# A change to a kernel

A Trainium2 kernel in raw Bass. Each change is traced through the code before it is run; then its result is given, and at the end why.

## The inputs

The reference program's inputs, by name, type and shape:

~~~text
x: float32 [32, 32, 256]
itok_B_0_7: int32 [32]
fside_8xS_0: float32 [8, 32]
itok_B_1_198: int32 [32]
L0_cond_weights: float32 [8, 32, 32]
L0_attn_Wq: float32 [256, 256]
L0_attn_Wkv: float32 [256, 128]
L0_attn_Wo: float32 [256, 256]
L0_attn_bo: float32 [256]
L0_cond2_weights: float32 [200, 32, 32]
L0_ffn_w_gate: float32 [1024, 256]
L0_ffn_w_up: float32 [1024, 256]
L0_ffn_w_down: float32 [256, 1024]
~~~

## The kernel

This version passes the check below.

~~~python
from contextlib import ExitStack
import numpy as np
import concourse.bass as bass
from concourse import mybir
F32 = mybir.dt.float32
F32R = mybir.dt.float32r
I32 = mybir.dt.int32
ALU = mybir.AluOpType
ACT = mybir.ActivationFunctionType
AX_X = mybir.AxisListType.X
P = 128
B, T, C = 32, 32, 256
H, KVH = 16, 4
HD = C // H
REP = H // KVH
NSUBJ, NCOND = 8, 200
HID = 1024
GB = P // T
NG = B // GB
CG = 2
NCH = NG // CG
CB = CG * GB
CT = CG * P
KT = C // P
RH = REP // 2
MT = HID // P
GRING = 4
LAG = 2
MASKED = -1.0e38
def tables():
    p = np.arange(P)
    ident = np.eye(P, dtype=np.float32)
    start = 2.0 ** (-2.0 ** (-(np.log2(H) - 3.0)))
    slopes = np.array([start ** (i + 1) for i in range(H)], np.float32)
    g, t = (p // T)[:, None, None, None], (p % T)[:, None, None, None]
    r2, j, s = np.arange(2)[:, None, None], np.arange(RH)[:, None], np.arange(T)
    slope = slopes[(2 * j + r2) * KVH + g]
    alibi = np.where(s <= t, slope * (s - t).astype(np.float32), np.float32(MASKED))
    alibi = np.broadcast_to(alibi, (P, 2, RH, T)).reshape(P, P).astype(np.float32)
    head = (((p // HD) % KVH)[:, None] == np.arange(KVH)).astype(np.float32)
    batch = ((p // T)[:, None] == np.arange(GB)).astype(np.float32)
    number = p[:, None].astype(np.float32)
    return np.ascontiguousarray(np.concatenate([ident, alibi, head, batch, number], axis=1))
NTAB = 2 * P + KVH + GB + 1
def adaln_attn_ffn(nc, x, index, subject_row, side, table, w_cond, w_cond2, w_qkv, w_o, b_o, w_ffn, out):
    ctx = ExitStack()
    with ctx:
        def sb(name, shape, dt=F32):
            return ctx.enter_context(nc.sbuf_tensor(name, shape, dt))
        def bank(name):
            return ctx.enter_context(nc.psum_tensor(name, [P, 512], F32))
        def sem(name):
            return ctx.enter_context(nc.semaphore(name))
        tab = sb("tab", [P, NTAB])
        ident = tab[:, 0:P]
        alibi = tab[:, P:2 * P]
        head_mask = tab[:, 2 * P:2 * P + KVH]
        batch_mask = tab[:, 2 * P + KVH:2 * P + KVH + GB]
        number_of_p = tab[:, 2 * P + KVH + GB:NTAB]
        idx_in = sb("idx_in", [P, 2 * NG + 1], I32)
        idx = sb("idx", [P, 2 * NG], I32)
        subj = sb("subj", [NSUBJ, B], I32)
        side_sb = sb("side_sb", [NSUBJ, T])
        onehot = sb("onehot", [NSUBJ, B])
        side_of = sb("side_of", [NSUBJ, B, T])
        ones = sb("ones", [NSUBJ, P])
        bias_bc = sb("bias_bc", [P, B * T])
        wc1 = sb("wc1", [P, NG, T])
        wc2 = sb("wc2", [P, NG, T])
        w1bd = sb("w1bd", [P, NG, GB, T])
        w2bd = sb("w2bd", [P, NG, GB, T])
        wqkv_sb = sb("wqkv_sb", [P, KT, 2 * C])
        wo_sb = sb("wo_sb", [P, KT, C])
        bo_sb = sb("bo_sb", [P, C])
        wf = sb("wf", [P, MT, 3 * C])
        wf_hi = sb("wf_hi", [P, MT, 3 * C], F32R)
        wf_lo = sb("wf_lo", [P, MT, 3 * C], F32R)
        x_sb = sb("x_sb", [P, NG, C])
        xb = sb("xb", [P, NG, C])
        x1 = sb("x1", [P, NG, C])
        yT = sb("yT", [P, 2, KT, CT])
        qz = sb("qz", [P, 2, CB, 2, RH, T])
        kbd = sb("kbd", [P, 2, CB, KVH, T])
        vbdT = sb("vbdT", [P, 2, CB, KVH, T])
        vbd = sb("vbd", [P, 2, CB, P])
        sc = sb("sc", [P, 2, CB, P])
        mx = sb("mx", [P, 2, CB * REP])
        sm = sb("sm", [P, 2, CB * REP])
        rs = sb("rs", [P, 2, CB * REP])
        pT = sb("pT", [P, 2, CB, P])
        aT = sb("aT", [P, 2, RH, CB, T])
        z_hi = sb("z_hi", [P, 2, KT, CT], F32R)
        z_lo = sb("z_lo", [P, 2, KT, CT], F32R)
        th = sb("th", [P, 2, CT])
        silu2 = sb("silu2", [P, 2, CT])
        gated = sb("gated", [P, GRING, CT])
        g_hi = sb("g_hi", [P, GRING, CT], F32R)
        g_lo = sb("g_lo", [P, GRING, CT], F32R)
        out_sb = sb("out_sb", [P, 2, CG, C])
        bank_yz = bank("bank_yz")
        bank_qo = bank("bank_qo")
        bank_kv = bank("bank_kv")
        bank_sp = [bank("bank_sp0"), bank("bank_sp1")]
        bank_gu = [bank("bank_gu0"), bank("bank_gu1")]
        bank_dn = bank("bank_dn")
        ld_idx, ld_tab, ld_subj, ld_side = sem("ld_idx"), sem("ld_tab"), sem("ld_subj"), sem("ld_side")
        ld_x0, ld_x, ld_wqkv = sem("ld_x0"), sem("ld_x"), sem("ld_wqkv")
        ld_wo, ld_bo = sem("ld_wo"), sem("ld_bo")
        ld_wf = [sem(f"ld_wf{m}") for m in range(MT)]
        got_w1 = [sem(f"got_w1_{c}") for c in range(NCH)]
        got_w2 = [sem(f"got_w2_{c}") for c in range(NCH)]
        stored = [sem(f"stored{n}") for n in range(2)]
        pe_bias, pe_y, pe_q, pe_kv = sem("pe_bias"), sem("pe_y"), sem("pe_q"), sem("pe_kv")
        pe_s, pe_vt, pe_pv = sem("pe_s"), sem("pe_vt"), sem("pe_pv")
        pe_wo, pe_z, pe_gu, pe_dn = sem("pe_wo"), sem("pe_z"), sem("pe_gu"), sem("pe_dn")
        idx_ready, onehot_ready, side_ready = sem("idx_ready"), sem("onehot_ready"), sem("side_ready")
        ones_ready, bias_ready = sem("ones_ready"), sem("bias_ready")
        w1_ready, w2_ready, y_ready = sem("w1_ready"), sem("w2_ready"), sem("y_ready")
        kbd_ready, vbdT_ready = sem("kbd_ready"), sem("vbdT_ready")
        s_turned, s_biased, max_ready = sem("s_turned"), sem("s_biased"), sem("max_ready")
        sum_ready, recip_ready, pT_ready = sem("sum_ready"), sem("recip_ready"), sem("pT_ready")
        x1_ready, zlo_ready, silu_ready, gated_ready = (
            sem("x1_ready"), sem("zlo_ready"), sem("silu_ready"), sem("gated_ready"))
        out_ready = sem("out_ready")
        q_ready, v_ready, exp_ready, a_ready = sem("q_ready"), sem("v_ready"), sem("exp_ready"), sem("a_ready")
        zhi_ready, tanh_ready, ghi_ready, whi_ready = (
            sem("zhi_ready"), sem("tanh_ready"), sem("ghi_ready"), sem("whi_ready"))
        qz_zeroed, xb_ready, shifted, normed = sem("qz_zeroed"), sem("xb_ready"), sem("shifted"), sem("normed")
        glo_ready, wlo_ready = sem("glo_ready"), sem("wlo_ready")
        BIAS_PARTS = [(slice(0, CT), bank_sp[0]), (slice(CT, 2 * CT), bank_gu[0]), (slice(2 * CT, 4 * CT), bank_gu[1])]
        x_rows = x.rearrange("(g p) f -> p g f", p=P)
        out_rows = out.rearrange("(g p) f -> p g f", p=P)
        block = ctx.enter_context(nc.Block())
        @block.sync
        def _(sp):
            sp.dma_start(idx_in[:], index).then_inc(ld_idx, 16)
            sp.dma_start(x_sb[:, 0:CG, :], x_rows[:, 0:CG, :]).then_inc(ld_x0, 16)
            sp.dma_start(tab[:], table).then_inc(ld_tab, 16)
            sp.dma_start(subj[:], subject_row).then_inc(ld_subj, 16)
            sp.dma_start(side_sb[:], side).then_inc(ld_side, 16)
            sp.dma_start(wqkv_sb[:], w_qkv).then_inc(ld_wqkv, 16)
            sp.wait_ge(got_w1[0], 16 * CG)
            for m in range(2):
                sp.dma_start(wf[:, m, :], w_ffn[:, m, :]).then_inc(ld_wf[m], 16)
            sp.dma_start(x_sb[:, CG:NG, :], x_rows[:, CG:NG, :]).then_inc(ld_x, 16)
            sp.dma_start(bo_sb[:], b_o).then_inc(ld_bo, 16)
            sp.dma_start(wo_sb[:], w_o).then_inc(ld_wo, 16)
            for m in range(2, MT):
                sp.dma_start(wf[:, m, :], w_ffn[:, m, :]).then_inc(ld_wf[m], 16)
            for c in range(NCH):
                sp.wait_ge(out_ready, c + 1)
                sp.dma_start(out_rows[:, c * CG:(c + 1) * CG, :], out_sb[:, c % 2]).then_inc(stored[c % 2], 16)
            for n in range(2):
                sp.wait_ge(stored[n], 16 * NCH // 2)
        @block.gpsimd
        def _(pool):
            def gather(table_rows, dst, col, grp, done):
                pool.indirect_dma_start(
                    dst[:, grp, :], None, table_rows,
                    bass.IndirectOffsetOnAxis(ap=idx[:, col + grp:col + grp + 1], axis=0)).then_inc(done, 16)
            def gather1(c):
                for grp in range(c * CG, (c + 1) * CG):
                    gather(w_cond.rearrange("n c d -> (n c) d"), wc1, 0, grp, got_w1[c])
            def gather2(c):
                for grp in range(c * CG, (c + 1) * CG):
                    gather(w_cond2.rearrange("n c d -> (n c) d"), wc2, NG, grp, got_w2[c])
            def add_bo(c):
                pool.wait_ge(ld_x, 16)
                pool.wait_ge(ld_x0, 16)
                pool.wait_ge(ld_bo, 16)
                pool.tensor_tensor(xb[:, c * CG:(c + 1) * CG, :], x_sb[:, c * CG:(c + 1) * CG, :],
                                   bo_sb[:].unsqueeze(1).to_broadcast([P, CG, C]), ALU.add).then_inc(xb_ready, 1)
            def shift(c, k):
                n = c * CG + k
                pool.wait_ge(max_ready, n + 1)
                v = sc[:, c % 2, k * GB:(k + 1) * GB, :].rearrange("p b (r s) -> p (b r) s", s=T)
                m = mx[:, c % 2, k * GB * REP:(k + 1) * GB * REP]
                pool.tensor_tensor(v, v, m.unsqueeze(2).to_broadcast([P, GB * REP, T]),
                                   ALU.subtract).then_inc(shifted, 1)
            def norm(c, k):
                n = c * CG + k
                pool.wait_ge(recip_ready, n + 1)
                v = sc[:, c % 2, k * GB:(k + 1) * GB, :].rearrange("p b (r s) -> p (b r) s", s=T)
                m = rs[:, c % 2, k * GB * REP:(k + 1) * GB * REP]
                pool.tensor_tensor(v, v, m.unsqueeze(2).to_broadcast([P, GB * REP, T]),
                                   ALU.mult).then_inc(normed, 1)
            def low_gated(i):
                pool.wait_ge(ghi_ready, i + 1)
                pool.tensor_tensor(g_lo[:, i % GRING, :], gated[:, i % GRING, :],
                                   g_hi[:, i % GRING, :].bitcast(F32), ALU.subtract).then_inc(glo_ready, 1)
            pool.memset(qz[:].rearrange("p a b r j t -> p (a b r j t)"), 0.0).then_inc(qz_zeroed, 1)
            pool.wait_ge(idx_ready, 1)
            gather1(0)
            gather1(1)
            gather2(0)
            gather1(2)
            gather2(1)
            gather1(3)
            gather2(2)
            gather2(3)
            shift(0, 0)
            shift(0, 1)
            norm(0, 0)
            norm(0, 1)
            add_bo(0)
            for c in range(NCH):
                for m in range(MT):
                    low_gated(c * MT + m)
                    if c + 1 < NCH:
                        if m in (0, 1):
                            shift(c + 1, m)
                        if m in (2, 3):
                            norm(c + 1, m - 2)
                        if m == 4:
                            add_bo(c + 1)
        @block.scalar
        def _(act):
            def round_weights(m):
                act.wait_ge(ld_wf[m], 16)
                act.copy(wf_hi[:, m, :], wf[:, m, :]).then_inc(whi_ready, 1)
            def q_out(c):
                act.wait_ge(pe_q, c + 1)
                if c == 0:
                    act.wait_ge(qz_zeroed, 1)
                q = bank_qo[:].rearrange("p (j b t) -> p b j t", j=RH, b=CB)
                for r2 in range(2):
                    rows = slice(64 * r2, 64 * r2 + 64)
                    last = act.activation(qz[rows, c % 2, :, r2, :, :], q[rows], ACT.Copy, scale=HD ** -0.5)
                last.then_inc(q_ready, 1)
            def v_out(c, k):
                act.wait_ge(pe_vt, c * CG + k + 1)
                act.copy(vbd[:, c % 2, k * GB:(k + 1) * GB, :],
                         bank_kv[:].rearrange("p (b n) -> p b n", b=GB)).then_inc(v_ready, 1)
            def exp(c, k):
                act.wait_ge(shifted, c * CG + k + 1)
                v = sc[:, c % 2, k * GB:(k + 1) * GB, :]
                act.activation(v, v, ACT.Exp).then_inc(exp_ready, 1)
            def a_out(c, k):
                act.wait_ge(pe_pv, c * CG + k + 1)
                o = bank_sp[k][:].rearrange("p (b r j t) -> p r j b t", b=GB, r=2, j=RH)
                for r2 in range(2):
                    rows = slice(64 * r2, 64 * r2 + 64)
                    last = act.copy(aT[rows, c % 2, :, k * GB:(k + 1) * GB, :], o[rows, r2])
                last.then_inc(a_ready, 1)
            def z_out(c):
                act.wait_ge(pe_z, c + 1)
                act.copy(z_hi[:, c % 2], bank_yz[:].rearrange("p (f t) -> p f t", f=KT)).then_inc(zhi_ready, 1)
            def tanh(i):
                act.wait_ge(pe_gu, i + 1)
                act.activation(th[:, i % 2, :], bank_gu[i % 2][:, 0:CT], ACT.Tanh, scale=0.5).then_inc(tanh_ready, 1)
            def round_gated(i):
                act.wait_ge(gated_ready, i + 1)
                act.copy(g_hi[:, i % GRING, :], gated[:, i % GRING, :]).then_inc(ghi_ready, 1)
            round_weights(0)
            round_weights(1)
            q_out(0)
            v_out(0, 0)
            v_out(0, 1)
            round_weights(2)
            exp(0, 0)
            exp(0, 1)
            round_weights(3)
            round_weights(4)
            a_out(0, 0)
            a_out(0, 1)
            q_out(1)
            z_out(0)
            for m in range(5, MT):
                round_weights(m)
            for c in range(NCH):
                for m in range(MT):
                    i = c * MT + m
                    if c + 1 < NCH:
                        if m in (0, 1):
                            v_out(c + 1, m)
                        if m in (1, 2):
                            exp(c + 1, m - 1)
                        if m in (4, 5):
                            a_out(c + 1, m - 4)
                        if m == 7:
                            z_out(c + 1)
                    if c + 2 < NCH and m == 3:
                        q_out(c + 2)
                    tanh(i)
                    round_gated(i)
        @block.vector
        def _(dve):
            def block_diagonal(c, src, dst, got, done):
                dve.wait_ge(got[c], 16 * CG)
                g = slice(c * CG, (c + 1) * CG)
                dve.tensor_tensor(dst[:, g], src[:, g].unsqueeze(2).to_broadcast([P, CG, GB, T]),
                                  batch_mask.unsqueeze(1).unsqueeze(3).to_broadcast([P, CG, GB, T]),
                                  ALU.mult).then_inc(done, 1)
            def side_rows(n):
                cols = BIAS_PARTS[n][0]
                b = slice(cols.start // T, cols.stop // T)
                shape = [NSUBJ, b.stop - b.start, T]
                dve.wait_ge(onehot_ready, 1)
                dve.wait_ge(ld_side, 16)
                dve.tensor_tensor(side_of[:, b], onehot[:, b].unsqueeze(2).to_broadcast(shape),
                                  side_sb[:].unsqueeze(1).to_broadcast(shape), ALU.mult).then_inc(side_ready, 1)
            def bias_out(n):
                cols, bnk = BIAS_PARTS[n]
                dve.wait_ge(pe_bias, n + 1)
                dve.tensor_copy(bias_bc[:, cols], bnk[:, 0:cols.stop - cols.start]).then_inc(bias_ready, 1)
            def y_out(c):
                dve.wait_ge(pe_y, c + 1)
                dve.wait_ge(bias_ready, min(c, 2) + 1)
                dve.tensor_tensor(yT[:, c % 2], bank_yz[:].rearrange("p (f t) -> p f t", f=KT),
                                  bias_bc[:, c * CT:(c + 1) * CT].unsqueeze(1).to_broadcast([P, KT, CT]),
                                  ALU.add).then_inc(y_ready, 1)
            def head_blocks(c, n, dst, done):
                dve.wait_ge(pe_kv, c + 1)
                src = bank_kv[:, n * CT:(n + 1) * CT].rearrange("p (b t) -> p b t", b=CB)
                dve.tensor_tensor(dst[:, c % 2], src.unsqueeze(2).to_broadcast([P, CB, KVH, T]),
                                  head_mask.unsqueeze(1).unsqueeze(3).to_broadcast([P, CB, KVH, T]),
                                  ALU.mult).then_inc(done, 1)
            def k_out(c):
                head_blocks(c, 0, kbd, kbd_ready)
            def v_blocks(c):
                head_blocks(c, 1, vbdT, vbdT_ready)
            def low_weights(m):
                dve.wait_ge(whi_ready, m + 1)
                dve.tensor_tensor(wf_lo[:, m, :], wf[:, m, :], wf_hi[:, m, :].bitcast(F32),
                                  ALU.subtract).then_inc(wlo_ready, 1)
            def row_max(c, k):
                n = c * CG + k
                v = sc[:, c % 2, k * GB:(k + 1) * GB, :]
                dve.wait_ge(pe_s, n + 1)
                dve.transpose(v.rearrange("p b n -> p (b n)"), bank_sp[k][:]).then_inc(s_turned, 1)
                dve.wait_ge(s_turned, n + 1)
                dve.tensor_tensor(v, v, alibi.unsqueeze(1).to_broadcast([P, GB, P]), ALU.add).then_inc(s_biased, 1)
                dve.wait_ge(s_biased, n + 1)
                dve.tensor_reduce(mx[:, c % 2, k * GB * REP:(k + 1) * GB * REP],
                                  v.rearrange("p b (r s) -> p (b r) s", s=T), AX_X, ALU.max).then_inc(max_ready, 1)
            def row_sum(c, k):
                n = c * CG + k
                cols = slice(k * GB * REP, (k + 1) * GB * REP)
                dve.wait_ge(exp_ready, n + 1)
                dve.tensor_reduce(sm[:, c % 2, cols],
                                  sc[:, c % 2, k * GB:(k + 1) * GB, :].rearrange("p b (r s) -> p (b r) s", s=T),
                                  AX_X, ALU.add).then_inc(sum_ready, 1)
                dve.wait_ge(sum_ready, n + 1)
                dve.reciprocal(rs[:, c % 2, cols], sm[:, c % 2, cols]).then_inc(recip_ready, 1)
            def turn_probs(c, k):
                dve.wait_ge(normed, c * CG + k + 1)
                b = slice(k * GB, (k + 1) * GB)
                dve.transpose(pT[:, c % 2, b, :].rearrange("p b n -> p (b n)"),
                              sc[:, c % 2, b, :].rearrange("p b n -> p (b n)")).then_inc(pT_ready, 1)
            def x1_out(c):
                g = slice(c * CG, (c + 1) * CG)
                dve.wait_ge(pe_wo, c + 1)
                dve.wait_ge(xb_ready, c + 1)
                dve.tensor_tensor(x1[:, g], bank_qo[:].rearrange("p (g f) -> p g f", g=CG), xb[:, g],
                                  ALU.add).then_inc(x1_ready, 1)
            def z_low(c):
                dve.wait_ge(zhi_ready, c + 1)
                dve.tensor_tensor(z_lo[:, c % 2], bank_yz[:].rearrange("p (f t) -> p f t", f=KT),
                                  z_hi[:, c % 2].bitcast(F32), ALU.subtract).then_inc(zlo_ready, 1)
            def gate(i):
                dve.wait_ge(tanh_ready, i + 1)
                dve.scalar_tensor_tensor(out=silu2[:, i % 2, :], in0=th[:, i % 2, :], scalar=1.0,
                                         in1=bank_gu[i % 2][:, 0:CT], op0=ALU.add, op1=ALU.mult).then_inc(silu_ready, 1)
                dve.wait_ge(silu_ready, i + 1)
                if i >= GRING:
                    dve.wait_ge(glo_ready, i - GRING + 1)
                dve.scalar_tensor_tensor(out=gated[:, i % GRING, :], in0=silu2[:, i % 2, :], scalar=0.5,
                                         in1=bank_gu[i % 2][:, CT:2 * CT], op0=ALU.mult,
                                         op1=ALU.mult).then_inc(gated_ready, 1)
            def result(c):
                g = slice(c * CG, (c + 1) * CG)
                dve.wait_ge(pe_dn, c + 1)
                if c >= 2:
                    dve.wait_ge(stored[c % 2], 16 * (c // 2))
                dve.tensor_tensor(out_sb[:, c % 2], bank_dn[:].rearrange("p (g f) -> p g f", g=CG), x1[:, g],
                                  ALU.add).then_inc(out_ready, 1)
            dve.memset(ones[:], 1.0).then_inc(ones_ready, 1)
            dve.wait_ge(ld_idx, 16)
            dve.scalar_tensor_tensor(out=idx[:], in0=idx_in[:, 0:2 * NG], scalar=float(T),
                                     in1=idx_in[:, 2 * NG:].to_broadcast([P, 2 * NG]), op0=ALU.mult,
                                     op1=ALU.add).then_inc(idx_ready, 1)
            dve.wait_ge(ld_subj, 16)
            dve.wait_ge(ld_tab, 16)
            dve.tensor_scalar(onehot[:], subj[:], number_of_p[0:NSUBJ], None, ALU.is_equal).then_inc(onehot_ready, 1)
            side_rows(0)
            block_diagonal(0, wc1, w1bd, got_w1, w1_ready)
            bias_out(0)
            side_rows(1)
            side_rows(2)
            y_out(0)
            low_weights(0)
            block_diagonal(1, wc1, w1bd, got_w1, w1_ready)
            k_out(0)
            v_blocks(0)
            low_weights(1)
            row_max(0, 0)
            row_max(0, 1)
            bias_out(1)
            y_out(1)
            row_sum(0, 0)
            row_sum(0, 1)
            turn_probs(0, 0)
            turn_probs(0, 1)
            block_diagonal(0, wc2, w2bd, got_w2, w2_ready)
            low_weights(2)
            k_out(1)
            x1_out(0)
            z_low(0)
            v_blocks(1)
            bias_out(2)
            for m in range(3, MT):
                low_weights(m)
            for c in range(NCH):
                for m in range(MT):
                    if c + 1 < NCH:
                        if m in (0, 1):
                            row_max(c + 1, m)
                        if m in (2, 3):
                            row_sum(c + 1, m - 2)
                        if m in (3, 4):
                            turn_probs(c + 1, m - 3)
                        if m == 5:
                            block_diagonal(c + 1, wc2, w2bd, got_w2, w2_ready)
                        if m == 6:
                            x1_out(c + 1)
                        if m == 7:
                            z_low(c + 1)
                    if c + 2 < NCH:
                        if m == 0:
                            block_diagonal(c + 2, wc1, w1bd, got_w1, w1_ready)
                        if m == 2:
                            y_out(c + 2)
                        if m == 4:
                            k_out(c + 2)
                        if m == 5:
                            v_blocks(c + 2)
                    if m == 2 and c > 0:
                        result(c - 1)
                    gate(c * MT + m)
            result(NCH - 1)
        @block.tensor
        def _(pe):
            def bias_mm(n):
                cols, bnk = BIAS_PARTS[n]
                pe.wait_ge(side_ready, n + 1)
                pe.wait_ge(ones_ready, 1)
                pe.matmul(bnk[:, 0:cols.stop - cols.start], ones[:],
                          side_of[:].rearrange("n b d -> n (b d)")[:, cols], start=True, stop=True).then_inc(pe_bias, 1)
            def y_mm(c):
                pe.wait_ge(ld_x0 if c == 0 else ld_x, 16)
                pe.wait_ge(w1_ready, c + 1)
                if c > 1:
                    pe.wait_ge(zlo_ready, c - 1)
                for k in range(CG):
                    for ft in range(KT):
                        last = pe.matmul(bank_yz[:, ft * CT + k * P:ft * CT + (k + 1) * P],
                                         x_sb[:, c * CG + k, ft * P:(ft + 1) * P],
                                         w1bd[:, c * CG + k].rearrange("p b d -> p (b d)"), start=True, stop=True)
                last.then_inc(pe_y, 1)
            def q_mm(c):
                pe.wait_ge(y_ready, c + 1)
                if c > 1:
                    pe.wait_ge(x1_ready, c - 1)
                for j in range(RH):
                    for ft in range(KT):
                        last = pe.matmul(bank_qo[:, j * CT:(j + 1) * CT], wqkv_sb[:, ft, j * P:(j + 1) * P],
                                         yT[:, c % 2, ft, :], start=(ft == 0), stop=(ft == KT - 1))
                last.then_inc(pe_q, 1)
            def kv_mm(c):
                pe.wait_ge(y_ready, c + 1)
                pe.wait_ge(ld_wqkv, 16)
                if c > 0:
                    pe.wait_ge(v_ready, c * CG)
                for n in range(2):
                    for ft in range(KT):
                        last = pe.matmul(bank_kv[:, n * CT:(n + 1) * CT],
                                         wqkv_sb[:, ft, C + n * P:C + (n + 1) * P],
                                         yT[:, c % 2, ft, :], start=(ft == 0), stop=(ft == KT - 1))
                last.then_inc(pe_kv, 1)
            def score_mm(c, k, bank_free, count):
                pe.wait_ge(q_ready, c + 1)
                pe.wait_ge(kbd_ready, c + 1)
                pe.wait_ge(bank_free, count)
                for b in range(GB):
                    last = pe.matmul(bank_sp[k][:, b * P:(b + 1) * P],
                                     kbd[:, c % 2, k * GB + b].rearrange("p g s -> p (g s)"),
                                     qz[:, c % 2, k * GB + b].rearrange("p r j t -> p (r j t)"),
                                     start=True, stop=True)
                last.then_inc(pe_s, 1)
            def turn_v(c, k):
                pe.wait_ge(vbdT_ready, c + 1)
                if k > 0:
                    pe.wait_ge(v_ready, c * CG + k)
                for b in range(GB):
                    last = pe.transpose(bank_kv[:, b * P:(b + 1) * P],
                                        vbdT[:, c % 2, k * GB + b].rearrange("p g s -> p (g s)"), ident)
                last.then_inc(pe_vt, 1)
            def pv_mm(c, k):
                pe.wait_ge(pT_ready, c * CG + k + 1)
                pe.wait_ge(v_ready, c * CG + k + 1)
                pe.wait_ge(s_turned, c * CG + k + 1)
                for b in range(GB):
                    last = pe.matmul(bank_sp[k][:, b * P:(b + 1) * P], vbd[:, c % 2, k * GB + b, :],
                                     pT[:, c % 2, k * GB + b, :], start=True, stop=True)
                last.then_inc(pe_pv, 1)
            def wo_mm(c):
                pe.wait_ge(a_ready, (c + 1) * CG)
                pe.wait_ge(ld_wo, 16)
                pe.wait_ge(q_ready, min(c + 2, NCH))
                for k in range(CG):
                    for j in range(RH):
                        last = pe.matmul(bank_qo[:, k * C:(k + 1) * C],
                                         aT[:, c % 2, j, k * GB:(k + 1) * GB, :].rearrange("p b t -> p (b t)"),
                                         wo_sb[:, j, :], start=(j == 0), stop=(j == RH - 1))
                last.then_inc(pe_wo, 1)
            def z_mm(c):
                pe.wait_ge(x1_ready, c + 1)
                pe.wait_ge(w2_ready, c + 1)
                for k in range(CG):
                    for ft in range(KT):
                        last = pe.matmul(bank_yz[:, ft * CT + k * P:ft * CT + (k + 1) * P],
                                         x1[:, c * CG + k, ft * P:(ft + 1) * P],
                                         w2bd[:, c * CG + k].rearrange("p b d -> p (b d)"), start=True, stop=True)
                last.then_inc(pe_z, 1)
            def up_mm(i):
                c, m = i // MT, i % MT
                pe.wait_ge(zlo_ready, c + 1)
                pe.wait_ge(wlo_ready, m + 1)
                if i > 1:
                    pe.wait_ge(gated_ready, i - 1)
                for n in range(2):
                    at = 0
                    for ft in range(KT):
                        cols = slice((n * KT + ft) * P, (n * KT + ft + 1) * P)
                        for w, z in ((wf_hi, z_hi), (wf_hi, z_lo), (wf_lo, z_hi)):
                            last = pe.matmul(bank_gu[i % 2][:, n * CT:(n + 1) * CT], w[:, m, cols],
                                             z[:, c % 2, ft, :], start=(at == 0), stop=(at == 3 * KT - 1))
                            at += 1
                last.then_inc(pe_gu, 1)
            def down_mm(i):
                c, m = i // MT, i % MT
                pe.wait_ge(glo_ready, i + 1)
                if m == 0 and c > 0:
                    pe.wait_ge(out_ready, c)
                for k in range(CG):
                    for n, (g, w) in enumerate(((g_hi, wf_hi), (g_hi, wf_lo), (g_lo, wf_hi))):
                        last = pe.matmul(bank_dn[:, k * C:(k + 1) * C], g[:, i % GRING, k * P:(k + 1) * P],
                                         w[:, m, 2 * C:3 * C], start=(m == 0 and k == 0 and n == 0),
                                         stop=(m == MT - 1 and n == 2), skip_group_check=True)
                if m == MT - 1:
                    last.then_inc(pe_dn, 1)
            pe.wait_ge(ld_tab, 16)
            bias_mm(0)
            y_mm(0)
            kv_mm(0)
            q_mm(0)
            turn_v(0, 0)
            score_mm(0, 0, bias_ready, 1)
            score_mm(0, 1, bias_ready, 1)
            turn_v(0, 1)
            y_mm(1)
            bias_mm(1)
            kv_mm(1)
            q_mm(1)
            pv_mm(0, 0)
            pv_mm(0, 1)
            wo_mm(0)
            z_mm(0)
            bias_mm(2)
            for i in range(NCH * MT + LAG):
                c, m = i // MT, i % MT
                if c + 1 < NCH:
                    if m in (0, 1):
                        score_mm(c + 1, m, a_ready, c * CG + m + 1)
                        turn_v(c + 1, m)
                    if m in (4, 5):
                        pv_mm(c + 1, m - 4)
                    if m == 6:
                        wo_mm(c + 1)
                    if m == 7:
                        z_mm(c + 1)
                if c + 2 < NCH:
                    if m == 1:
                        y_mm(c + 2)
                    if m == 3:
                        kv_mm(c + 2)
                        q_mm(c + 2)
                if i >= LAG:
                    down_mm(i - LAG)
                if i < NCH * MT:
                    up_mm(i)
def kernel(**inputs):
    import concourse.bacc as bacc
    from concourse.bass_utils import run_bass_kernel_spmd
    def lay(a):
        return np.ascontiguousarray(a)
    a = {k: np.asarray(v) for k, v in inputs.items()}
    x = a["x"].reshape(B * T, C)
    index = [np.repeat(a[n].reshape(NG, GB).T, T, axis=0) for n in ("itok_B_0_7", "itok_B_1_198")]
    row_of_p = (np.arange(P) % T).astype(index[0].dtype)[:, None]
    wk, wv = a["L0_attn_Wkv"][:, :KVH * HD], a["L0_attn_Wkv"][:, KVH * HD:]
    w_qkv = np.concatenate([a["L0_attn_Wq"], wk, wk, wv, wv], axis=1).reshape(KT, P, 2 * C)
    gate_up = [a[n].reshape(MT, P, KT, P).transpose(3, 0, 2, 1).reshape(P, MT, C)
               for n in ("L0_ffn_w_gate", "L0_ffn_w_up")]
    down = a["L0_ffn_w_down"].reshape(C, MT, P).transpose(2, 1, 0)
    arrays = {
        "x": lay(x),
        "index": lay(np.concatenate(index + [row_of_p], axis=1)),
        "subject_row": lay(np.broadcast_to(a["itok_B_0_7"], (NSUBJ, B))),
        "side": lay(a["fside_8xS_0"]),
        "table": tables(),
        "w_cond": lay(a["L0_cond_weights"]),
        "w_cond2": lay(a["L0_cond2_weights"]),
        "w_qkv": lay(w_qkv.transpose(1, 0, 2)),
        "w_o": lay(a["L0_attn_Wo"].reshape(KT, P, C).transpose(1, 0, 2)),
        "b_o": lay(np.broadcast_to(a["L0_attn_bo"], (P, C))),
        "w_ffn": lay(np.concatenate(gate_up + [down], axis=2)),
    }
    nc = bacc.Bacc("TRN2", target_bir_lowering=False, num_devices=1)
    aps = [nc.dram_tensor(f"in_{k}", v.shape, mybir.dt.from_np(v.dtype), kind="ExternalInput").ap()
           for k, v in arrays.items()]
    out = nc.dram_tensor("out_x", (B * T, C), F32, kind="ExternalOutput").ap()
    adaln_attn_ffn(nc, *aps, out)
    r = run_bass_kernel_spmd(nc, [{f"in_{k}": v for k, v in arrays.items()}], core_ids=[0])
    return r.results[0]["out_x"].reshape(B, T, C)
~~~

## The check

Each version is built for the chip and then run in the instruction-level simulator with its race detector on. The run must end, and the outputs must be finite and agree with the reference within bounds. A version can fail by a data race, a semaphore race, a deadlock, NaN or inf, wrong values, a read of memory that it has not written, or a refusal by the build. The simulator fills memory that was never written with NaN and refuses most reads of bytes that still belong to an earlier tile.

## Change 1, to the kernel above

~~~diff
--- before.py
+++ after.py
@@ -24,8 +24,9 @@
 KT = C // P
 RH = REP // 2
 MT = HID // P
-GRING = 4
-LAG = 2
+GRING = 6
+DVE_LOW = 3
+LAG = 4
 MASKED = -1.0e38
 def tables():
     p = np.arange(P)
@@ -76,7 +77,6 @@
         wf_hi = sb("wf_hi", [P, MT, 3 * C], F32R)
         wf_lo = sb("wf_lo", [P, MT, 3 * C], F32R)
         x_sb = sb("x_sb", [P, NG, C])
-        xb = sb("xb", [P, NG, C])
         x1 = sb("x1", [P, NG, C])
         yT = sb("yT", [P, 2, KT, CT])
         qz = sb("qz", [P, 2, CB, 2, RH, T])
@@ -104,7 +104,8 @@
         bank_gu = [bank("bank_gu0"), bank("bank_gu1")]
         bank_dn = bank("bank_dn")
         ld_idx, ld_tab, ld_subj, ld_side = sem("ld_idx"), sem("ld_tab"), sem("ld_subj"), sem("ld_side")
-        ld_x0, ld_x, ld_wqkv = sem("ld_x0"), sem("ld_x"), sem("ld_wqkv")
+        ld_x = [sem("ld_x0"), sem("ld_x1"), sem("ld_x23")]
+        ld_wqkv = sem("ld_wqkv")
         ld_wo, ld_bo = sem("ld_wo"), sem("ld_bo")
         ld_wf = [sem(f"ld_wf{m}") for m in range(MT)]
         got_w1 = [sem(f"got_w1_{c}") for c in range(NCH)]
@@ -121,12 +122,12 @@
         sum_ready, recip_ready, pT_ready = sem("sum_ready"), sem("recip_ready"), sem("pT_ready")
         x1_ready, zlo_ready, silu_ready, gated_ready = (
             sem("x1_ready"), sem("zlo_ready"), sem("silu_ready"), sem("gated_ready"))
-        out_ready = sem("out_ready")
+        out_ready, wlo_dve = sem("out_ready"), sem("wlo_dve")
         q_ready, v_ready, exp_ready, a_ready = sem("q_ready"), sem("v_ready"), sem("exp_ready"), sem("a_ready")
         zhi_ready, tanh_ready, ghi_ready, whi_ready = (
             sem("zhi_ready"), sem("tanh_ready"), sem("ghi_ready"), sem("whi_ready"))
         qz_zeroed, xb_ready, shifted, normed = sem("qz_zeroed"), sem("xb_ready"), sem("shifted"), sem("normed")
-        glo_ready, wlo_ready = sem("glo_ready"), sem("wlo_ready")
+        glo_ready, wlo_pool = sem("glo_ready"), sem("wlo_pool")
         BIAS_PARTS = [(slice(0, CT), bank_sp[0]), (slice(CT, 2 * CT), bank_gu[0]), (slice(2 * CT, 4 * CT), bank_gu[1])]
         x_rows = x.rearrange("(g p) f -> p g f", p=P)
         out_rows = out.rearrange("(g p) f -> p g f", p=P)
@@ -134,19 +135,19 @@
         @block.sync
         def _(sp):
             sp.dma_start(idx_in[:], index).then_inc(ld_idx, 16)
-            sp.dma_start(x_sb[:, 0:CG, :], x_rows[:, 0:CG, :]).then_inc(ld_x0, 16)
+            sp.dma_start(x_sb[:, 0:CG, :], x_rows[:, 0:CG, :]).then_inc(ld_x[0], 16)
             sp.dma_start(tab[:], table).then_inc(ld_tab, 16)
             sp.dma_start(subj[:], subject_row).then_inc(ld_subj, 16)
             sp.dma_start(side_sb[:], side).then_inc(ld_side, 16)
             sp.dma_start(wqkv_sb[:], w_qkv).then_inc(ld_wqkv, 16)
             sp.wait_ge(got_w1[0], 16 * CG)
-            for m in range(2):
+            sp.dma_start(x_sb[:, CG:2 * CG, :], x_rows[:, CG:2 * CG, :]).then_inc(ld_x[1], 16)
+            for m in range(MT):
                 sp.dma_start(wf[:, m, :], w_ffn[:, m, :]).then_inc(ld_wf[m], 16)
-            sp.dma_start(x_sb[:, CG:NG, :], x_rows[:, CG:NG, :]).then_inc(ld_x, 16)
-            sp.dma_start(bo_sb[:], b_o).then_inc(ld_bo, 16)
-            sp.dma_start(wo_sb[:], w_o).then_inc(ld_wo, 16)
-            for m in range(2, MT):
-                sp.dma_start(wf[:, m, :], w_ffn[:, m, :]).then_inc(ld_wf[m], 16)
+                if m == 3:
+                    sp.dma_start(bo_sb[:], b_o).then_inc(ld_bo, 16)
+                    sp.dma_start(wo_sb[:], w_o).then_inc(ld_wo, 16)
+            sp.dma_start(x_sb[:, 2 * CG:NG, :], x_rows[:, 2 * CG:NG, :]).then_inc(ld_x[2], 16)
             for c in range(NCH):
                 sp.wait_ge(out_ready, c + 1)
                 sp.dma_start(out_rows[:, c * CG:(c + 1) * CG, :], out_sb[:, c % 2]).then_inc(stored[c % 2], 16)
@@ -165,10 +166,9 @@
                 for grp in range(c * CG, (c + 1) * CG):
                     gather(w_cond2.rearrange("n c d -> (n c) d"), wc2, NG, grp, got_w2[c])
             def add_bo(c):
-                pool.wait_ge(ld_x, 16)
-                pool.wait_ge(ld_x0, 16)
+                pool.wait_ge(ld_x[min(c, 2)], 16)
                 pool.wait_ge(ld_bo, 16)
-                pool.tensor_tensor(xb[:, c * CG:(c + 1) * CG, :], x_sb[:, c * CG:(c + 1) * CG, :],
+                pool.tensor_tensor(x1[:, c * CG:(c + 1) * CG, :], x_sb[:, c * CG:(c + 1) * CG, :],
                                    bo_sb[:].unsqueeze(1).to_broadcast([P, CG, C]), ALU.add).then_inc(xb_ready, 1)
             def shift(c, k):
                 n = c * CG + k
@@ -184,6 +184,10 @@
                 m = rs[:, c % 2, k * GB * REP:(k + 1) * GB * REP]
                 pool.tensor_tensor(v, v, m.unsqueeze(2).to_broadcast([P, GB * REP, T]),
                                    ALU.mult).then_inc(normed, 1)
+            def low_weights(m):
+                pool.wait_ge(whi_ready, m + 1)
+                pool.tensor_tensor(wf_lo[:, m, :], wf[:, m, :], wf_hi[:, m, :].bitcast(F32),
+                                   ALU.subtract).then_inc(wlo_pool, 1)
             def low_gated(i):
                 pool.wait_ge(ghi_ready, i + 1)
                 pool.tensor_tensor(g_lo[:, i % GRING, :], gated[:, i % GRING, :],
@@ -203,16 +207,20 @@
             norm(0, 0)
             norm(0, 1)
             add_bo(0)
+            for m in range(DVE_LOW, MT):
+                low_weights(m)
             for c in range(NCH):
                 for m in range(MT):
-                    low_gated(c * MT + m)
                     if c + 1 < NCH:
-                        if m in (0, 1):
-                            shift(c + 1, m)
-                        if m in (2, 3):
-                            norm(c + 1, m - 2)
-                        if m == 4:
+                        if m in (1, 2):
+                            shift(c + 1, m - 1)
+                        if m in (3, 4):
+                            norm(c + 1, m - 3)
+                        if m == 5:
                             add_bo(c + 1)
+                    if c * MT + m > 0:
+                        low_gated(c * MT + m - 1)
+            low_gated(NCH * MT - 1)
         @block.scalar
         def _(act):
             def round_weights(m):
@@ -251,38 +259,41 @@
             def round_gated(i):
                 act.wait_ge(gated_ready, i + 1)
                 act.copy(g_hi[:, i % GRING, :], gated[:, i % GRING, :]).then_inc(ghi_ready, 1)
-            round_weights(0)
-            round_weights(1)
+            for m in range(3):
+                round_weights(m)
             q_out(0)
             v_out(0, 0)
             v_out(0, 1)
-            round_weights(2)
+            round_weights(3)
+            round_weights(4)
             exp(0, 0)
             exp(0, 1)
-            round_weights(3)
-            round_weights(4)
+            round_weights(5)
+            q_out(1)
             a_out(0, 0)
             a_out(0, 1)
-            q_out(1)
+            round_weights(6)
+            round_weights(7)
             z_out(0)
-            for m in range(5, MT):
-                round_weights(m)
             for c in range(NCH):
                 for m in range(MT):
                     i = c * MT + m
                     if c + 1 < NCH:
                         if m in (0, 1):
                             v_out(c + 1, m)
-                        if m in (1, 2):
-                            exp(c + 1, m - 1)
-                        if m in (4, 5):
-                            a_out(c + 1, m - 4)
-                        if m == 7:
-                            z_out(c + 1)
-                    if c + 2 < NCH and m == 3:
+                        if m in (2, 3):
+                            exp(c + 1, m - 2)
+                        if m == 6:
+                            a_out(c + 1, 0)
+                            a_out(c + 1, 1)
+                    if c + 2 < NCH and m == 5:
                         q_out(c + 2)
                     tanh(i)
-                    round_gated(i)
+                    if i > 0:
+                        round_gated(i - 1)
+                    if c + 1 < NCH and m == MT - 1:
+                        z_out(c + 1)
+            round_gated(NCH * MT - 1)
         @block.vector
         def _(dve):
             def block_diagonal(c, src, dst, got, done):
@@ -322,7 +333,7 @@
             def low_weights(m):
                 dve.wait_ge(whi_ready, m + 1)
                 dve.tensor_tensor(wf_lo[:, m, :], wf[:, m, :], wf_hi[:, m, :].bitcast(F32),
-                                  ALU.subtract).then_inc(wlo_ready, 1)
+                                  ALU.subtract).then_inc(wlo_dve, 1)
             def row_max(c, k):
                 n = c * CG + k
                 v = sc[:, c % 2, k * GB:(k + 1) * GB, :]
@@ -351,7 +362,7 @@
                 g = slice(c * CG, (c + 1) * CG)
                 dve.wait_ge(pe_wo, c + 1)
                 dve.wait_ge(xb_ready, c + 1)
-                dve.tensor_tensor(x1[:, g], bank_qo[:].rearrange("p (g f) -> p g f", g=CG), xb[:, g],
+                dve.tensor_tensor(x1[:, g], bank_qo[:].rearrange("p (g f) -> p g f", g=CG), x1[:, g],
                                   ALU.add).then_inc(x1_ready, 1)
             def z_low(c):
                 dve.wait_ge(zhi_ready, c + 1)
@@ -392,24 +403,22 @@
             block_diagonal(1, wc1, w1bd, got_w1, w1_ready)
             k_out(0)
             v_blocks(0)
-            low_weights(1)
+            bias_out(1)
+            y_out(1)
             row_max(0, 0)
             row_max(0, 1)
-            bias_out(1)
-            y_out(1)
+            low_weights(1)
             row_sum(0, 0)
             row_sum(0, 1)
             turn_probs(0, 0)
             turn_probs(0, 1)
+            k_out(1)
             block_diagonal(0, wc2, w2bd, got_w2, w2_ready)
             low_weights(2)
-            k_out(1)
             x1_out(0)
             z_low(0)
             v_blocks(1)
             bias_out(2)
-            for m in range(3, MT):
-                low_weights(m)
             for c in range(NCH):
                 for m in range(MT):
                     if c + 1 < NCH:
@@ -417,14 +426,12 @@
                             row_max(c + 1, m)
                         if m in (2, 3):
                             row_sum(c + 1, m - 2)
-                        if m in (3, 4):
-                            turn_probs(c + 1, m - 3)
-                        if m == 5:
+                        if m in (4, 5):
+                            turn_probs(c + 1, m - 4)
+                        if m == 6:
                             block_diagonal(c + 1, wc2, w2bd, got_w2, w2_ready)
-                        if m == 6:
+                        if m == 7:
                             x1_out(c + 1)
-                        if m == 7:
-                            z_low(c + 1)
                     if c + 2 < NCH:
                         if m == 0:
                             block_diagonal(c + 2, wc1, w1bd, got_w1, w1_ready)
@@ -434,9 +441,11 @@
                             k_out(c + 2)
                         if m == 5:
                             v_blocks(c + 2)
-                    if m == 2 and c > 0:
+                    if m == 3 and c > 0:
                         result(c - 1)
                     gate(c * MT + m)
+                    if c + 1 < NCH and m == MT - 1:
+                        z_low(c + 1)
             result(NCH - 1)
         @block.tensor
         def _(pe):
@@ -447,7 +456,7 @@
                 pe.matmul(bnk[:, 0:cols.stop - cols.start], ones[:],
                           side_of[:].rearrange("n b d -> n (b d)")[:, cols], start=True, stop=True).then_inc(pe_bias, 1)
             def y_mm(c):
-                pe.wait_ge(ld_x0 if c == 0 else ld_x, 16)
+                pe.wait_ge(ld_x[min(c, 2)], 16)
                 pe.wait_ge(w1_ready, c + 1)
                 if c > 1:
                     pe.wait_ge(zlo_ready, c - 1)
@@ -525,9 +534,14 @@
             def up_mm(i):
                 c, m = i // MT, i % MT
                 pe.wait_ge(zlo_ready, c + 1)
-                pe.wait_ge(wlo_ready, m + 1)
+                if m < DVE_LOW:
+                    pe.wait_ge(wlo_dve, m + 1)
+                else:
+                    pe.wait_ge(wlo_pool, m + 1 - DVE_LOW)
                 if i > 1:
                     pe.wait_ge(gated_ready, i - 1)
+                else:
+                    pe.wait_ge(bias_ready, i + 2)
                 for n in range(2):
                     at = 0
                     for ft in range(KT):
@@ -552,43 +566,45 @@
             pe.wait_ge(ld_tab, 16)
             bias_mm(0)
             y_mm(0)
+            bias_mm(1)
             kv_mm(0)
             q_mm(0)
+            y_mm(1)
             turn_v(0, 0)
             score_mm(0, 0, bias_ready, 1)
             score_mm(0, 1, bias_ready, 1)
             turn_v(0, 1)
-            y_mm(1)
-            bias_mm(1)
             kv_mm(1)
             q_mm(1)
+            bias_mm(2)
             pv_mm(0, 0)
             pv_mm(0, 1)
             wo_mm(0)
             z_mm(0)
-            bias_mm(2)
             for i in range(NCH * MT + LAG):
                 c, m = i // MT, i % MT
                 if c + 1 < NCH:
                     if m in (0, 1):
                         score_mm(c + 1, m, a_ready, c * CG + m + 1)
                         turn_v(c + 1, m)
-                    if m in (4, 5):
-                        pv_mm(c + 1, m - 4)
                     if m == 6:
+                        pv_mm(c + 1, 0)
+                        pv_mm(c + 1, 1)
+                    if m == 7:
                         wo_mm(c + 1)
-                    if m == 7:
-                        z_mm(c + 1)
                 if c + 2 < NCH:
-                    if m == 1:
+                    if m == 2:
                         y_mm(c + 2)
                     if m == 3:
                         kv_mm(c + 2)
+                    if m == 4:
                         q_mm(c + 2)
                 if i >= LAG:
                     down_mm(i - LAG)
                 if i < NCH * MT:
                     up_mm(i)
+                if c + 1 < NCH and m == MT - 1:
+                    z_mm(c + 1)
 def kernel(**inputs):
     import concourse.bacc as bacc
     from concourse.bass_utils import run_bass_kernel_spmd
~~~

### Trace

Step 1. The diff in order.
- Constants: GRING 6, LAG 4, DVE_LOW 3. `xb` removed.
- Semaphores: `ld_x` becomes three; `wlo_dve` and `wlo_pool` replace `wlo_ready`.
- sync: x chunk 1, then wf, with bo and wo after m=3, then the rest of x.
- gpsimd: `add_bo` writes x1; weights 3..7 get their low parts here; shift, norm and add_bo sit one m later; `low_gated` trails by one.
- scalar: prologue reordered; exp at m 2,3; both a_out at m 6; q_out at m 5; `round_gated(i - 1)` after `tanh(i)`; z_out after them at m 7.
- vector: prologue reordered; turn_probs at 4,5; block_diagonal at 6; x1_out at 7; result at 3; z_low after gate at 7.
- tensor: bias_mm and y_mm(1) earlier; new wlo and bias waits in up_mm; pv at 6; wo at 7; y, kv, q at 2, 3, 4; z_mm after up_mm at 7.

Step 2. Space. `xb` frees 8 KiB per partition. gated, g_hi and g_lo each grow by two slots of 1 KiB, so 6 KiB. The net is a saving.

Step 3. x loads. `ld_x[min(c, 2)]` gives 0, 1, 2, 2 for c=0..3. The DMAs cover groups 0-1, 2-3 and 4-7. y_mm and add_bo both touch only groups 2c and 2c+1, so each chunk is covered. One DMA per semaphore, waited at its full 16.

Step 4. x1 in place. `add_bo(c)` writes x1 groups 2c, 2c+1 and increments xb_ready. `x1_out(c)` waits `xb_ready, c + 1`, reads the same bytes elementwise and overwrites them. The readers z_mm and result follow x1_ready or the same chain. Pool never returns to those groups.

Step 5. Split weights. vector runs low_weights 0, 1, 2, giving wlo_dve 1..3. Pool runs 3..7, giving wlo_pool 1..5. up_mm with m=2 waits wlo_dve 3; m=3 waits wlo_pool 1; m=7 waits 5. Each semaphore has one incrementing engine. The pool operands are all SBUF, and low_gated already shows an F32R subtract output there. Pool's low_weights(7) needs whi_ready 8, which scalar gives after a_out(0,1); that needs only normed 2, issued earlier on pool. No cycle.

Step 6. Prologue on tensor. bias_mm(1) needs side_ready 2. vector reaches side_rows(1) after bias_out(0), which needs pe_bias 1 from the first matmul; y_mm(0) needs w1_ready 1, produced before bias_out(0). kv_mm(0) waits y_ready 1, so y_mm(1) may overwrite bank_yz. y_mm(1) waits w1_ready 2, produced after low_weights(0), which needs whi_ready 1; scalar does that first. vector then does k_out(0), v_blocks(0), bias_out(1) (pe_bias 2, issued before kv), and y_out(1). turn_v(0,0) waits vbdT_ready 1, so bank_kv has been read.

Step 7. Does q_out(1) before a_out(0,0) on scalar block? It needs pe_q 2. q_mm(1) follows kv_mm(1), which waits v_ready 2 (v_out(0,1), earlier on scalar) and y_ready 2. It precedes pv_mm(0,0) on tensor. k_out(1) also needs only pe_kv 2. Bank_qo was read by q_out(0), since scores waited q_ready 1. The chain runs on.

Step 8. The bias banks. bias_mm(2) writes bank_gu1 before pv. vector no longer does weights 3..7 after bias_out(2), so the old wlo wait no longer covers it. For i=0 the new wait is `bias_ready` 2, and for i=1 it is 3: bias_out(1) read bank_gu0, bias_out(2) read bank_gu1. y_mm(2) later waits nothing on them but y_out(2) waits bias_ready 3.

Step 9. Rings. gate(i) with i=6 waits glo_ready 1, so round_gated(0) and low_gated(0) have finished with gated slot 0. Could round_gated(6) overwrite g_hi slot 0 under down_mm(0)? round_gated(6) waits gated_ready 7, hence tanh(6), hence pe_gu 7 from up_mm(6). down_mm(0) is issued at i=4, ahead of it, and the Trainium skill's tensor page says matmuls complete in program order. Generally down(i-6) stands at trip i-2. g_lo follows through ghi_ready. th and silu2 are two deep; up_mm(i) waits gated_ready i-1, which is gate(i-2).

Step 10. Loop, trip c=0, m=0..3. score(1,0) waits a_ready 1, q_ready 2, kbd_ready 2: all prologue. turn_v(1,1) waits v_ready 3, from scalar's m=0. vector's row_sum(1,0) at m=2 waits exp, on scalar m=2, which waits shifted, on pool m=1 ahead of low_gated(0), needing max from vector m=0. At m=3, shift(1,1) was on pool m=2 after low_gated(0), which needs round_gated(0) on scalar m=1 after tanh(1). up(1) is issued already. y_mm(2) at m=2 waits zlo_ready 1; kv_mm(2) at m=3 waits y_ready 3 from vector m=2 and v_ready 4 from scalar m=1.

Step 11. m=4..7. turn_probs(1,0) at m=4 needs norm on pool m=3, after low_gated(1), whose round is scalar m=2. turn_probs(1,1) at m=5 needs pool m=4, after low_gated(2), scalar m=3. pv at m=6 and a_out at m=6 meet before up(6) and tanh(6). wo_mm(1) at m=7 waits a_ready 4 and q_ready 3; q_out(2) is scalar m=5 and q_mm(2) tensor m=4. x1_out(1) at m=7 needs xb_ready 2, pool m=5. z_mm(1) follows up(7), z_out(1) follows tanh(7), z_low(1) follows gate(7); up(8) waits zlo_ready 2. Consistent orders.

Step 12. Middle and last. result(c-1) at m=3 waits pe_dn c; down(8c-1) is at trip 8c+3 before up(8c+3), and needs glo_ready 8c, pool's trip 8c, whose round follows tanh(8c). For c=1 that is down(7) at i=11. down(8) at i=12 waits out_ready 1, vector's m=3. In the last chunk q_ready is 4 by min. Trips 32..35 issue down 28..31; round_gated(31) and low_gated(31) stand after the loops.

Step 13. Bank reuse. bank_yz: y_mm(c+2) waits z_low(c); z_mm(c+1) follows kv_mm(c+2), which waited y_ready. bank_qo: q_mm(c+2) waits x1_ready c+1, wo_mm(c+1) waits q_ready c+3. bank_kv: kv_mm waits both v_outs. bank_sp: pv waits s_turned, the next score waits a_ready. z_hi's old slot was read by up_mm trips issued before z_mm(c+1), and z_out waits pe_z. The other double buffers, `out_sb` apart, are released through the same in-order tensor chain; `result(c)` waits `stored` before it reuses `out_sb`.

Step 14. Weighing. No fault stands. The riskiest access is round_gated's write of g_hi in a ring of 6 with lag 4, closed by `act.wait_ge(gated_ready, i + 1)` through up_mm(i), issued behind down_mm(i-4). The removed bias cover is closed by `pe.wait_ge(bias_ready, i + 2)`. The forecast is a pass.

Verdict before the run: it passes the check (chance of passing: 90 in 100).

### Result

The version passed the check.

## Why change 1 passed

A near version failed with a data race:

~~~text
PsumBankConflict: PSUM bank conflict (core 0): PE WRITE(bank_gu1) and the earlier DVE READ(bank_gu1) both use PSUM bank 6, partitions 0-31, and nothing orders them: the earlier instruction is DVE instruction #35 and engine PE is only synchronized with DVE instructions through #34.
Prior Instruction I-551 : DVE TensorCopy wait:S[pe_bias]>=3 out=[dt.float32@bias_bc_set+512:[[1024, 128], [1, 512]]] in=[dt.float32@bank_gu1_set:[[512, 128], [1, 512]]]  update:S[bias_ready]++1
[cut]
~~~

From that version to this one:

~~~diff
--- before.py
+++ after.py
@@ -541,4 +541,6 @@
                 if i > 1:
                     pe.wait_ge(gated_ready, i - 1)
+                else:
+                    pe.wait_ge(bias_ready, i + 2)
                 for n in range(2):
                     at = 0
~~~

The place that could most easily have broken is the first reuse of `bank_gu1`. `bias_mm(2)` fills it, `bias_out(2)` reads it on vector, and `up_mm(1)` overwrites it. The new `pe.wait_ge(bias_ready, i + 2)` asks for 3 at i=1, so the read has finished.

The near version lacks only that `else` branch. Its message names this pair: DVE TensorCopy with `pe_bias>=3` reading `bank_gu1`, against a PE write. PE was synchronized through DVE #34, likely `v_blocks(1)`, which `turn_v(1, 0)` waits for. #35 is `bias_out(2)`, the next instruction. `zlo_ready` 1 and `wlo_dve` 2 both come earlier on vector.

In the old kernel `y_mm(2)` stood at `m == 1`, before `up_mm(1)`. Its `w1_ready` 3 came from `block_diagonal(2, ...)`, after `bias_out(2)`. The change moves it to `m == 2`, too late.

The deciding rule comes from the message and the Trainium skill's PSUM page: accesses by two engines to one bank and quadrant must be ordered. At i=0, `bias_ready` 2 adds nothing, since `zlo_ready` 1 already follows `bias_out(1)`.

On a chip. No chip run of this version is shown, and a pass in the simulator leaves that open.

The trace in hindsight. Step 8 decided the case, with the right closing line. Its account of the old protection is false: "the old wlo wait no longer covers it". At i=1 that wait asked for `wlo_ready` 2, given before `bias_out(2)`. The cover was `y_mm(2)` waiting for `w1_ready` 3, which moved from m=1 to m=2. The same step says that `y_mm(2)` "waits nothing on them", which misses this: `w1_ready` 3 is given after `bias_out(2)` on vector, so that wait does order the read of `bank_gu1`.

Step 5 says `a_out(0, 1)` "needs only normed 2". `pv_mm(0, 1)` also waits for `v_ready` 2 and `s_turned` 2, and `q_out(1)` stands before it on scalar. No cycle follows, since the pool work these need is issued earlier.

The pass settles the doubts about cycles and ring reuse for the simulator.

To carry over. When an instruction moves later in an engine's stream, list what its waits also ordered for the instructions it used to precede. Here a moved `y_mm` had been guarding the first overwrite of a PSUM bank borrowed for setup.
